# A change to a kernel

A Trainium2 kernel in raw Bass. Each change is traced through the code before it is run; then its result is given, and at the end why.

## The inputs

From the reference program:

~~~python
kernel_name = 'mk_seq_postln_d1_jaxref_r8_03d467'
~~~

The reference program's inputs, by name, type and shape:

~~~text
L0_attn_x: float32 [1, 2048, 128]
L0_attn_W_in: float32 [784, 128]
L0_attn_dt_W: float32 [16, 16]
L0_attn_dt_b: float32 [16]
L0_attn_A_log: float32 [16]
L0_attn_D_param: float32 [16]
L0_attn_W_out: float32 [128, 128]
L0_attn_norm_w: float32 [128]
L0_ffn_keys: float32 [16, 128]
L0_ffn_w1: float32 [16, 512, 128]
L0_ffn_b1: float32 [16, 512]
L0_ffn_w2: float32 [16, 128, 512]
L0_ffn_b2: float32 [16, 128]
L0_ffn_rw: float32 [16, 128]
L0_ffn_rb: float32 [16]
~~~

## The kernel

This version passes the check below. Parts that the changes do not touch are left out, as marked.

~~~python
from contextlib import ExitStack
import numpy as np
import concourse.bass as bass
from concourse import mybir
ALU = mybir.AluOpType
ACT = mybir.ActivationFunctionType
AX_X = mybir.AxisListType.X
F32 = mybir.dt.float32
BF16 = mybir.dt.bfloat16
I32 = mybir.dt.int32
U32 = mybir.dt.uint32
P = 128
D = 128
S = 2048
NT = S // P
H, HD, NS = 16, 8, 16
Q = 64
NC = P // Q
# ... lines 19 to 26 stand in the diff
NP = NT // 2
NA, NB = 4, 10
NF, NM = S * TOPK // P, E // 2
# ... lines 30 to 41 left out
EPS_LN, EPS_RMS = 1e-5, 1e-6
# ... lines 43 to 69 left out
def run_steps(eng, body, n, unroll, lo, last, top=None, first=0):
    hi = lo + (n - lo) // unroll * unroll
# ... lines 72 to 84 left out
def wait_apart(eng, waits, past, past_value):
    waits = [(sem, v if isinstance(v, int) else eng.to_reg(v)) for sem, v in waits]
    eng.wait_ge(past, past_value)
    for sem, v in waits:
        eng.wait_ge(sem, v)
def const_table():
# ... lines 91 to 110 left out
    at, out, n = {}, [], 0
    for k, v in cols.items():
        at[k] = (n, n + v.shape[1])
        n += v.shape[1]
# ... lines 115 to 121 stand in the diff
        return np.broadcast_to(v[None, :], (P, v.shape[0]))
    same = (p // Q) == (np.arange(P)[None] // Q)
    decay = same * ((p <= np.arange(P)[None]) * 1.0 - 0.5)
# ... lines 125 to 132 stand in the diff
        def sb(name, shape, dt=F32):
            return ctx.enter_context(nc.sbuf_tensor(name, shape, dt))
        def sem(name):
            return ctx.enter_context(nc.semaphore(name))
# ... lines 137 to 143 stand in the diff
        rows_all = sb("rows_all", [P, NT, ROW])
        ones, chunk = sb("ones", [P, P]), sb("chunk", [P, 2, P])
        winT = sb("winT", [D, 768])
        woutT = sb("woutT", [D, D])
        wonat, woutn = sb("wonat", [D, D]), sb("woutn", [D, DE])
        kT = sb("kT", [D, 2, E])
        kw, idkw = sb("kw", [D, E]), sb("idkw", [D, DE])
# ... lines 151 to 157 left out
        def view(*shape):
            n = int(np.prod(shape))
            a = shared[:, used[0]:used[0] + n]
            used[0] += n
            if len(shape) > 1:
# ... lines 163 to 172 stand in the diff
        fBz = sb("fBz", [P, NT, NC, H])
        ts, gs = (sb(n, [P, NT * NC, H]) for n in ("ts", "gs"))
        gm, ghalf = sb("gm", [P, NP, CP + 1, 4]), sb("ghalf", [P, NT * NC * 2, 4])
        gmx = sb("gmx", [P, NP, 4 * HD * (CP + 1)])
        hx = sb("hx", [P, 4 * HD * (CP + 1) + CP * NP])
        before = sb("before", [P, P], BF16)
# ... lines 179 to 181 left out
        def two(name, shape, dt=F32):
            return ring(2, name, shape, dt)
        sc01 = [view(H, Q) for i in range(2)]
        cbd = [view(2, NC, HR * Q) for i in range(2)]
# ... lines 186 to 192 stand in the diff
        yr, yg, yT = (two(n, [P, NC, D]) for n in ("yr", "yg", "yT"))
        ysq = sb("ysq", [P, NC, D])
        ss, lns, rs, lnv, rv, rw, xq, nmr = (two(n, [P, NC]) for n in ("ss", "lns", "rs", "lnv", "rv", "rw", "xq", "nmr"))
        bn, mv = two("bn", [P, NC, 6]), two("mv", [P, NC, 2])
# ... lines 197 to 243 left out
        bank = [psum[k][:, i * 512:(i + 1) * 512] for k in ("0", "1", "2", "34", "5", "67") for i in range(len(k))]
# ... lines 245 to 261 left out
        def c(name):
            return cst[:, at[name][0]:at[name][1]]
# ... lines 264 to 282 stand in the diff
                 "xz_dve ds_dve h_dve sm0_dve sm1_dve ys_dve y_dve yg_dve res_dve mv_dve x2_dve xq_dve kl_dve nm_dve lg_dve "
                 "mx_dve ix_dve gd_dve oh_dve pk_dve pl_dve base_dve ohs_dve sli_dve gr_dve gate_dve "
                 "cb_act bd_act b_act yit_act sq_act lns_act rs_act yt_act lnv_act rv_act x2_act pk_act e_act ge_act")
        s1 = {n: sem(n) for n in names.split()}
        sent, sent2 = sems("sent", TOPK), sems("sent_late", TOPK)
        cnt_mm, c2, tb_mm, tab_done = (sem(n) for n in "cnt_mm c2 tb_mm tab_done".split())
        gm_set, c1, tb0_mm, var_dve, rv_pool, ge_pool = (sem(n) for n in "gm_set c1 tb0_mm var_dve rv_pool ge_pool".split())
        names3 = "bt_mm h_mm yb_mm bt_act w1_dve w2_act ht_act yb_dve yw_act c_id id_dve gt_dve"
        s3 = {n: sem(n) for n in names3.split()}
# ... lines 292 to 294 left out
        sf = {n: sem(n) for n in names4.split()}
        y4in, oout = sems("y4in", NG), sem("oout")
# ... lines 297 to 303 stand in the diff
                stage(t)
        def pair(stage, m_, first=0):
            if first <= m_ < NP:
                stage(m_)
        def expert_of(engine, b):
            return expert_at(engine, b.val())
        def expert_at(engine, k):
            _, regs = nc.values_load_multi_w_load_instructions(
                tbi[0:1, 0, bass.ds(k, 1)], engines=[engine], min_val=0,
                max_val=E - 1, skip_runtime_bounds_check_because="the table holds counts cut to E - 1")
            return regs[0]
        @block.sync
        def _(sp):
# ... lines 317 to 329 stand in the diff
            sp.dma_start(w1s[:, :, 0:F + FB], d["w1T"]).then_inc(ld["w1"], 16)
            sp.dma_start(w1s[:, :, F + FB:WB], d["b2"].partition_broadcast(P).rearrange("p (e f) -> p e f", e=E)
                         ).then_inc(ld["b2"], 16)
            sp.dma_start(w2s[:], d["w2T"]).then_inc(ld["w2"], 16)
            sp.wait_ge(tab_done, 1)
            sp.wait_ge(s1["yi_mm"], NT - 2)
            for k in range(TOPK):
                sp.wait_ge(sent[k], 16 * 2 * EARLY)
            def rows_in(s):
# ... lines 339 to 341 left out
                if b.peeled and b.off == NE:
                    sp.wait_ge(tab_done, 2)
                    for k in range(TOPK):
                        sp.wait_ge(sent2[k], 16 * (NT - 2 * EARLY))
# ... lines 346 to 362 left out
            for g in range(NG):
                sp.wait_ge(sf["o_fin"], g + 1)
                for s in range(2):
                    sp.dma_start(d["out"].rearrange("(g s q i) d -> g s i q d", g=NG, s=2, q=NC)[g, s],
                                 o4[g][s * Q:(s + 1) * Q, :, :]).then_inc(oout, 16)
            sp.wait_ge(oout, 16 * 2 * NG)
        @block.tensor
        def _(pe):
            mm = pe.matmul
# ... lines 372 to 421 stand in the diff
                mm(bank[5][:, 32:32 + E], wonat[:, :], idkw[:, D:DE], start=True, stop=True).then_inc(ksq_mm, 1)
            def project(t):
# ... lines 424 to 429 stand in the diff
                    m = pe.transpose(bank[0][:, (j + 1) * P:(j + 2) * P], cb[t % 4][:, 2 + j, :], ident)
                m.then_inc(s1["pj_mm"], 1)
            def project_cb(t):
                after(s1["cb_act"], t)
                after(s1["bd_act"], t)
                pe.wait_ge(ld["win"], 16)
                pe.wait_ge(ld[f"xT{t // 4}"], 16)
                for k, c0 in enumerate((384, 512, 128, 256)):
                    m = mm(bank[2][:, k * P:(k + 1) * P], winT[:, c0:c0 + P], xT_all[:, t * P:(t + 1) * P],
                           start=True, stop=True)
                m.then_inc(s1["cbt_mm"], 1)
            def scores(t):
                after(s1["sm0_dve"], t)
                after(s1["sm1_dve"], t)
# ... lines 444 to 449 stand in the diff
                        for r, b in enumerate(score_banks):
                            rows = slice(r * HR * NS, (r + 1) * HR * NS)
                            m = mm(bank[b][q * Q:(q + 1) * Q, j * P:(j + 1) * P], c_[rows, 2 + j, q * Q:(q + 1) * Q],
# ... lines 453 to 473 stand in the diff
                for j in range(2):
                    for q in range(NC):
                        for s in range(2):
                            m = mm(bank[5][s * Q:(s + 1) * Q, q * D + j * 64:q * D + (j + 1) * 64],
# ... lines 478 to 480 left out
            def y_intra(t):
# ... lines 482 to 489 left out
                for a in (0, 2, 1, 3):
                    if a < 2:
                        pe.wait_ge(s1[f"sm{a}_dve"], t + 1)
# ... lines 493 to 497 left out
            def y_back(m_):
                pick = ident.rearrange("p (c z q w) -> p q c z w", c=4, z=2, q=NC)[:, :, :, 0, :]
                pe.wait_ge(s1["yit_act"], 2 * m_ + 2)
                for a in range(4):
                    for s in range(2):
                        y = bank[5][s * Q:(s + 1) * Q, 0:NC * D].rearrange("p (q a c w) -> p q a c w", q=NC, a=4, c=4)
                        m = mm(y[:, :, a, :, :], yiT[s][:, a * Q:(a + 1) * Q], pick, start=False, stop=(a == 3),
                               skip_group_check=True)
                m.then_inc(s1["y_mm"], 1)
            def skip_products(m_):
                if m_ == 0:
                    pe.wait_ge(wxd_done, 1)
                    pe.wait_ge(wo_done0, 2)
                for q in range(NC):
                    mm(bank[5][:, 256 + q * D:256 + (q + 1) * D], xTp[:, 2 * m_ + q, :], wxd[:, :], start=False, stop=True,
# ... lines 513 to 519 stand in the diff
                for q in range(NC):
                    m = pe.transpose(late[:, q * D:(q + 1) * D], yg[m_ % 2][:, q, :], ident)
                m.then_inc(s1["yt_mm"], 1)
            def out_product(m_):
                if m_ == 0:
                    pe.wait_ge(wo_done0, 2)
                    pe.wait_ge(ld["idn"], 16)
# ... lines 527 to 551 left out
            pe.wait_ge(ld["dtlow"], 16)
            mm(bank[5][:, 0:H], dtlow[:, 0:D], dtlow[:, D:D + H], start=True, stop=True).then_inc(wc_mm, 1)
# ... lines 554 to 577 stand in the diff
                mm(early_tab.rearrange("p (k b) -> p k b", k=2), ones[:, :], dg[:, 0:2, 0:NE], start=True, stop=True
                   ).then_inc(tb0_mm, 1)
# ... lines 580 to 621 left out
            def expert_out(b):
                u = b.slot(2)
                if b.mixed():
# ... lines 625 to 628 left out
                    for f in range(FB):
                        for h in range(2):
                            m = mm(out_bank(u)[h * HB:(h + 1) * HB, :], hT[u][:, f * P + h * HB:f * P + (h + 1) * HB],
                                   w2d[u][:, f, :] if h else w2s[:, bass.ds(ex, 1), f, :], start=(f == 0), stop=(f == FB - 1),
                                   skip_group_check=True)
# ... lines 634 to 706 left out
        def _(ve):
            tt, ts_, stt = ve.tensor_tensor, ve.tensor_scalar, ve.scalar_tensor_tensor
            def after(done, n):
                if n > 0:
                    ve.wait_ge(done, n)
            def by_head(a):
                return a.rearrange("p (h w) -> p h w", h=H)
            def skip_weights(_):
                ve.wait_ge(ld["win"], 16)
                tt(wxd[:].rearrange("p (h w) -> p h w", h=H), winT[:, 0:D].rearrange("p (h w) -> p h w", h=H),
                   sm("D_param").unsqueeze(2).broadcast_to([P, H, HD]), ALU.mult).then_inc(wxd_done, 1)
# ... lines 718 to 726 stand in the diff
            def router_bias(_):
                ve.wait_ge(ksq_mm, 2)
                tt(kb[:], sm("rb"), bank[5][:, 16:16 + E], ALU.subtract).then_inc(kb_done, 1)
            def out_weights(_):
                ve.wait_ge(ld["wout"], 16)
                ts_(woutn[:, 0:D], woutT[:], sm("norm_w"), None, ALU.mult).then_inc(wo_done0, 1)
            def out_keys(_):
                ve.wait_ge(ksq_mm, 2)
                ts_(woutn[:, D:DE], bank[5][:, 32:32 + E], sm("norm_w"), None, ALU.mult).then_inc(wo_done0, 1)
            def row_constants(_):
                ve.wait_ge(ld["cst"], 16)
# ... lines 738 to 768 stand in the diff
                m.then_inc(ts_dve, 1)
                k0, k1 = max(lo * NC - 1, 0), hi * NC - 1
                ve.wait_ge(ts_dve, g + 1)
# ... lines 772 to 778 stand in the diff
                m.then_inc(fB_dve, 1)
            def take_x(t):
                ve.wait_ge(fB_dve, 1 + (t >= NA) + (t >= NB))
                ve.wait_ge(s1["pj_mm"], t + 1)
                after(s1["yi_mm"], t - 3)
                tt(xz[t % 4][:].rearrange("p (h q w) -> p q h w", h=H, q=NC),
                   by_head(bank[0][:, 0:D]).unsqueeze(1).broadcast_to([P, NC, H, HD]),
                   fBz[:, t, :, :].unsqueeze(3).broadcast_to([P, NC, H, HD]), ALU.mult).then_inc(s1["xz_dve"], 1)
            def new_states(m_):
                ve.wait_ge(s1["st_mm"], 2 * m_ + 2)
                ve.wait_ge(gm_pool, 1 + (m_ >= 1) + (m_ >= NP // 2))
# ... lines 790 to 797 left out
            def causal(t, r):
# ... lines 799 to 801 left out
                tt(sc[t % 4][:, r * HH:(r + 1) * HH, :].rearrange("p (b h) i -> p b h i", b=2),
                   two_banks.rearrange("p b (h i) -> p b h i", h=H // 4),
                   sm("causal").unsqueeze(1).unsqueeze(1).broadcast_to([P, 2, H // 4, Q]), ALU.mult).then_inc(s1[f"sm{r}_dve"], 1)
            def causal0(t):
                causal(t, 0)
# ... lines 807 to 813 stand in the diff
                   bank[5][:, 0:NC * D].rearrange("p (q h w) -> p q h w", q=NC, h=H),
                   fC[:, :, m_, :].unsqueeze(3).broadcast_to([P, NC, H, HD]), ALU.mult).then_inc(s1["ys_dve"], 1)
            def y_add(m_):
# ... lines 817 to 829 stand in the diff
                for q in range(NC):
                    m = ve.bn_stats(bn[m_ % 2][:, q, :], out_rows(q))
# ... lines 832 to 849 left out
            def square_sums(m_):
                root_of_var(m_)
                if m_ == NP - 1:
                    tt(rw[m_ % 2][:], rv[m_ % 2][:], rv[m_ % 2][:], ALU.mult).then_inc(rw_dve, 1)
# ... lines 854 to 894 left out
            def next_base(m_):
                now = c("ebase") if m_ == 0 else base[m_ % 2][:]
                tt(base[(m_ + 1) % 2][:], late[:, 320:320 + E], now, ALU.add).then_inc(s1["base_dve"], 1)
            def place(m_):
# ... lines 899 to 901 left out
                tt(pos[m_ % 2][:], late[:, 288:288 + NC * E].rearrange("p (q e) -> p q e", q=NC),
                   now.unsqueeze(1).broadcast_to([P, NC, E]), ALU.add).then_inc(s1["pl_dve"], 1)
# ... lines 904 to 911 left out
            def gates(m_):
# ... lines 913 to 918 left out
                ve.reciprocal(gr[m_ % 2][:], gsum[m_ % 2][:]).then_inc(s1["gr_dve"], 1)
                ve.wait_ge(s1["gr_dve"], m_ + 1)
# ... lines 921 to 964 stand in the diff
            def early_shift():
                ve.wait_ge(c1, 1)
                ts_(nbi[:, 0, :], cnti[:], 7, None, ALU.arith_shift_right).then_inc(c1, 1)
# ... lines 968 to 970 left out
            def early_scan():
                ve.wait_ge(c1, 3)
                ve.tensor_tensor_scan(cum[:], ones[:, 0:E], nbf[:, 0, :], 0.0, ALU.mult, ALU.add).then_inc(c1, 1)
            def early_cut():
                ve.wait_ge(c1, 4)
                ts_(fulls[:, 1:E + 1], cum[:], float(NE), None, ALU.min).then_inc(c1, 1)
            def early_place():
                ve.wait_ge(c1, 5)
                ts_(cmp_[:], fulls[:, 1:E + 1], c("part"), None, ALU.is_le).then_inc(c1, 1)
                tt(ae[:], fulls[:, 1:E + 1], fulls[:, 0:E], ALU.subtract).then_inc(c1, 1)
            def early_expert():
                ve.wait_ge(c1, 6)
                ve.tensor_reduce(ev[:], cmp_[:], AX_X, ALU.add).then_inc(c1, 1)
                tt(cnb[:], cmp_[:], fulls[:, 1:E + 1], ALU.mult).then_inc(c1, 1)
# ... lines 985 to 988 left out
            def early_rows():
                ve.wait_ge(c1, 10)
                stt(out=t2[:], in0=ib[:], scalar=-float(P), in1=c("part_rows"), op0=ALU.mult, op1=ALU.add).then_inc(c1, 1)
            def early_row():
                ve.wait_ge(c1, 11)
                stt(out=lo_[:], in0=ev[:], scalar=float(S), in1=t2[:], op0=ALU.mult, op1=ALU.add).then_inc(c1, 1)
            def early_diag():
# ... lines 996 to 998 left out
                ts_(dg[:, 1, 0:NE], ident[:, 0:NE], lo_[:, 0:1], None, ALU.mult).then_inc(c1, 1)
# ... lines 1000 to 1003 left out
            def last_var():
                ve.wait_ge(s1["mv_dve"], NP)
                ve.wait_ge(s1["rv_act"], NP - 1)
                ts_(lnv[(NP - 1) % 2][:], mv[(NP - 1) % 2][:, :, 1], sm("eps")[:, 1:2], None, ALU.add).then_inc(var_dve, 1)
            for s in range(1, NP):
# ... lines 1009 to 1015 left out
                pair(gates, s - 3)
                if s == EARLY + 2:
# ... lines 1018 to 1023 stand in the diff
                if s == EARLY + 2:
                    early_scan()
                pair(res_moments, s - 2)
                pair(slots, s - 3)
                tile(take_x, 2 * s + 1, first=3)
# ... lines 1029 to 1034 stand in the diff
                tile(causal1, 2 * s)
                tile(causal0, 2 * s)
                pair(best, s - 2)
                pair(y_scale, s - 1)
                pair(below_best, s - 2)
                pair(y_add, s - 1)
                if s == EARLY + 2:
                    early_place()
                if s == EARLY + 2:
# ... lines 1044 to 1184 left out
            def out_bias(b):
# ... lines 1186 to 1195 left out
                tt(yb[u][:], out_bank(u), w1c[b.slot(RB)][:, F + FB:WB], ALU.add).then_inc(s3["yb_dve"], 1)
            def step3(s):
                for fn, lag in ((ids, 0), (take_w1, -1), (row_ids, 2), (out_bias, 2)):
                    if s.back(lag).live(NBLK):
                        fn(s.back(lag))
# ... lines 1201 to 1206 stand in the diff
            place(5)
            gated(6)
# ... lines 1209 to 1213 left out
            ve.wait_ge(ld["w1"], 16)
            ve.wait_ge(ld["b2"], 16)
            ve.wait_ge(s1["yi_mm"], NT - 2)
# ... lines 1217 to 1292 left out
            def sums(g):
                ve.wait_ge(y4in[g], 16)
                tt(s4[g], y4[g][:, :, 0:D], y4[g][:, :, D:2 * D], ALU.add).then_inc(sf["c_fin"], 1)
# ... lines 1296 to 1315 left out
        def _(ac):
            act, cp = ac.activation, ACT.Copy
# ... lines 1318 to 1348 stand in the diff
                ac.wait_ge(s1["h_dve"], m_ + 1)
                after(s1["yc_mm"], m_ - 1)
# ... lines 1351 to 1355 left out
            def cb_copy(t):
                after(s1["yc_mm"], (t - 2) // 2)
                after(s1["sc_mm"], t - 3)
                ac.wait_ge(s1["cbt_mm"], t + 1)
                act(cb[t % 4].rearrange("p k t -> p (k t)"), bank[2][:, :], cp).then_inc(s1["cb_act"], 1)
            def block_diag(t):
                ac.wait_ge(s1["cbt_mm"], t + 1)
                after(s1["sc_mm"], t - 1)
                for h in range(HR):
                    m = act(cbd[t % 2][:, :, :, h * Q:(h + 1) * Q],
                            bank[2][:, 0:2 * P].rearrange("p (j q i) -> p j q i", j=2, q=NC), cp, scale=sm("head2")[:, h:h + 1])
# ... lines 1367 to 1374 stand in the diff
                act(yiT[t % 2][:], turned_y, cp).then_inc(s1["yit_act"], 1)
            def square(m_):
# ... lines 1377 to 1382 left out
            def log_ms(m_):
                ac.wait_ge(s1["sq_act"], m_ + 1)
                after(s1["rs_act"], m_ - 1)
                act(lns[m_ % 2][:], ss[m_ % 2][:], ACT.Ln, scale=1.0 / D, bias=sm("eps")[:, 0:1]).then_inc(s1["lns_act"], 1)
            def inv_rms(m_):
                ac.wait_ge(s1["lns_act"], m_ + 1)
                after(s1["yg_dve"], m_ - 1)
                act(rs[m_ % 2][:], lns[m_ % 2][:], ACT.Exp, scale=-0.5).then_inc(s1["rs_act"], 1)
            def yT_copy(m_):
                ac.wait_ge(s1["yt_mm"], m_ + 1)
                after(s1["wo_mm"], m_ - 1)
                act(yT[m_ % 2][:].rearrange("p q d -> p (q d)"), late[:, 0:NC * D], cp).then_inc(s1["yt_act"], 1)
            def log_var(m_):
                ac.wait_ge(s1["mv_dve"], m_ + 1)
                after(s1["rv_act"], m_ - 1)
                act(lnv[m_ % 2][:], mv[m_ % 2][:, :, 1], ACT.Ln, bias=sm("eps")[:, 1:2]).then_inc(s1["lnv_act"], 1)
            def inv_dev(m_):
# ... lines 1400 to 1403 left out
                act(rw[m_ % 2][:], lnv[m_ % 2][:], ACT.Exp, scale=-1.0).then_inc(s1["rv_act"], 1)
            def rows_normed(m_):
                ac.wait_ge(s1["nm_dve"], m_ + 1)
                ac.wait_ge(s1["lg_dve"], m_ + 1)
                for q in range(NC):
                    m = act(rows_all[:, 2 * m_ + q, 0:D], out_rows(q), ACT.Identity, scale=rv[m_ % 2][:, q:q + 1],
                            bias=nmr[m_ % 2][:, q:q + 1])
                m.then_inc(s1["x2_act"], 1)
            def ids_packed(m_):
                ac.wait_ge(s1["ix_dve"], m_ + 1)
                act(rows_all[:, 2 * m_:2 * m_ + 2, RA:RI], i8[m_ % 2][:, :, 0:TOPK], cp).then_inc(s1["pk_act"], 1)
            def gate_exp(m_):
                ac.wait_ge(s1["gd_dve"], m_ + 1)
                after(s1["gate_dve"], m_ - 1)
# ... lines 1418 to 1454 stand in the diff
                tile(yiT_copy, 2 * s - 1)
                pair(rows_normed, s - 2)
# ... lines 1457 to 1460 left out
                if s < NP - 1:
                    pair(square, s - 1, first=0)
                tile(cb_copy, 2 * s + 2, first=4)
                if s < NP - 1:
# ... lines 1465 to 1473 stand in the diff
                tile(cb_copy, 2 * s + 3, first=5)
                if s < NP - 1:
                    pair(states_out, s, first=1)
# ... lines 1477 to 1480 left out
            def bt_copy(b):
# ... lines 1482 to 1484 left out
                act(xbT[b.slot(2)][:], turned_rows(), cp).then_inc(s3["bt_act"], 1)
            def gelu(b):
# ... lines 1487 to 1497 left out
                for f in range(FB):
                    m = act(hT[u][:, f * P:(f + 1) * P], hidden_bank(u)[:, f * P:(f + 1) * P], ACT.Gelu,
                            bias=w[:, F + f:F + f + 1])
# ... lines 1501 to 1554 left out
            def shifted(g):
                ac.wait_ge(sf["sh_fin"], g + 1)
                for t in range(GT):
                    at_t = g * GT + t
                    m = act(o4[g][:, t, :], bank[g][:, t * D:(t + 1) * D], ACT.Identity, scale=rv4[:, at_t:at_t + 1],
                            bias=sh4[:, at_t:at_t + 1])
# ... lines 1561 to 1568 left out
        def _(po):
# ... lines 1570 to 1621 left out
                po.tensor_tensor(of_chunks, of_chunks, sm("head16").unsqueeze(1).broadcast_to([P, k1 - k0, H]),
                                 ALU.mult).then_inc(gm_set, 1)
# ... lines 1624 to 1671 left out
def kernel(**inputs):
# ... lines 1673 to 1678 left out
    win = a["L0_attn_W_in"]
# ... lines 1680 to 1702 left out
~~~

## The check

Each version is built for the chip and then run in the instruction-level simulator with its race detector on. The run must end, and the outputs must be finite and agree with the reference within bounds. A version can fail by a data race, a semaphore race, a deadlock, NaN or inf, wrong values, a read of memory that it has not written, or a refusal by the build. The simulator fills memory that was never written with NaN and refuses most reads of bytes that still belong to an earlier tile.

## Change 1, to the kernel above

~~~diff
--- before.py
+++ after.py
@@ -19,8 +19,7 @@
 HH = H // 2
 CP = 2 * NC
 HR = H // 8
-ZG = 4
-NZ = -(-NT // ZG)
+XG = 4
 DE = D + 16
 E, TOPK, F = 16, 4, 512
 FB = F // P
@@ -115,7 +114,7 @@
         out.append(v.astype(np.float32))
     return at, np.ascontiguousarray(np.concatenate(out, 1))
 SMALL = {"dt_b": (0, 16), "A_log": (16, 32), "D_param": (32, 48), "rb": (48, 64), "norm_w": (64, 65), "eps": (65, 67),
-         "decay": (67, 195), "causal": (195, 259), "head2": (259, 261), "head16": (261, 277)}
+         "decay": (67, 195), "causal": (195, 259), "head2": (259, 261), "head16": (261, 277), "dt_bT": (277, 278)}
 def small_table(dt_b, a_log, d_param, rb, norm_w):
     p = np.arange(P)[:, None]
     def rep(v):
@@ -125,8 +124,9 @@
     causal = (p % Q <= np.arange(Q)[None]) * 1.0
     head2 = (p % (HR * NS) // NS == np.arange(HR)[None]) * 1.0
     head16 = (p // NS == np.arange(H)[None] % HH) * 1.0
+    dt_bt = np.tile(np.concatenate([dt_b, np.zeros(H)]), 4)[:, None]
     return np.concatenate([rep(dt_b), rep(a_log), rep(d_param), rep(rb), norm_w[:, None],
-                           rep(np.array([EPS_RMS, EPS_LN])), decay, causal, head2, head16], 1).astype(np.float32)
+                           rep(np.array([EPS_RMS, EPS_LN])), decay, causal, head2, head16, dt_bt], 1).astype(np.float32)
 def block_and_moe(nc, d, debug=None):
     at, _ = const_table()
     with ExitStack() as ctx:
@@ -137,7 +137,7 @@
         def sems(name, n):
             return [sem(f"{name}{i}") for i in range(n)]
         cst = sb("cst", [P, at["of_half"][1]])
-        small = sb("small", [P, SMALL["head16"][1]])
+        small = sb("small", [P, SMALL["dt_bT"][1]])
         dtlow = sb("dtlow", [16, D + 16])
         xT_all = sb("xT_all", [D, S])
         xTp = sb("xTp", [D, NT, P])
@@ -163,10 +163,10 @@
                 names = " ".join("abcd"[:len(shape)])
                 a = a.rearrange(f"p ({names}) -> p {names}", **dict(zip("abcd", shape)))
             return a
-        wdt = sb("wdt", [D, H])
+        wdt = sb("wdt", [D, 2 * H])
+        dtT = sb("dtT", [P, XG * P])
         wxd = sb("wxd", [D, D])
-        sil_all = sb("sil_all", [P, NT, D])
-        dtu, dta, dts, dA = (sb(n, [P, NT, H]) for n in ("dtu", "dta", "dts", "dA"))
+        dta, dts, dA = (sb(n, [P, NT, H]) for n in ("dta", "dts", "dA"))
         expA = sb("expA", [P, H])
         fC = sb("fC", [P, NC, NP, H])
         fE = sb("fE", [P, NT, H])
@@ -186,7 +186,9 @@
         used[0] = 4096
         cb = [view(4, P) for i in range(4)]
         sc = sc01 + [view(H, Q) for i in range(2)]
-        bs = two("bs", [P, H * NS])
+        bz = sb("bz", [P, 4, H * NS + D])
+        ez = sb("ez", [P, NC, D])
+        sil = two("sil", [P, NC, D])
         xz = ring(4, "xz", [P, NC * D])
         yiT = two("yiT", [P, NC * D])
         hs = two("hs", [P, CP, 2, D // 2])
@@ -264,19 +266,21 @@
         def sm(name):
             return small[:, SMALL[name][0]:SMALL[name][1]]
         ident = c("ident")
-        Z_BANKS, DT_BANKS = (6, 1, 3, 4), (6, 1)
-        def decay_sums(g):
-            return bank[5][:, P:2 * P] if g == 0 else bank[1][:, 0:2 * (NB - NA) * H]
+        dt_turned = bank[6][:, :].rearrange("p (t h) -> p t h", t=NT)[:, :, 0:H]
+        decay_sums = bank[3][:, 0:2 * NT * H]
         def chunk_totals(g, k):
-            w = (NA, NB - NA, NT - NB)[g] * H
-            return bank[7][:, k * w:(k + 1) * w] if g == 0 else bank[1][:, (2 + k) * w:(3 + k) * w]
+            lo, hi = GROUPS[g]
+            return bank[1][:, k * NT * H + lo * H:k * NT * H + hi * H]
+        def z_of(m_):
+            return bz[:, 2 * m_ % 4:2 * m_ % 4 + 2, H * NS:H * NS + D]
         ld = {k: sem("ld_" + k) for k in "cst small dtlow xT0 xT1 xT2 xT3 win wout won k idn w1 w2 b2".split()}
         zero_set, zero_out = sem("zero_set"), sem("zero_out")
-        z_mm, sil_act, wxd_done, xTp_pool = sem("z_mm"), sem("sil_act"), sem("wxd_done"), sem("xTp_pool")
-        wc_mm, wc_cp, dtp_mm, dec_mm, dta_dve, exp_act, ln_act, expa_act = (
-            sem(n) for n in "wc_mm wc_cp dtp_mm dec_mm dta_dve exp_act ln_act expa_act".split())
-        dtu_dve, dts_dve, dA_dve, ts_dve, gs_dve, fE_act, fC_act, gx_act, fB_dve, gm_pool = (
-            sem(n) for n in "dtu_dve dts_dve dA_dve ts_dve gs_dve fE_act fC_act gx_act fB_dve gm_pool".split())
+        wxd_done, xTp_pool = sem("wxd_done"), sem("xTp_pool")
+        z_act, z_dve = sem("z_act"), sem("z_dve")
+        wc_mm, wc_cp, dtp_mm, dec_mm, dtc_dve, dtc_exp_act, ln_act, expa_act = (
+            sem(n) for n in "wc_mm wc_cp dtp_mm dec_mm dtc_dve dtc_exp_act ln_act expa_act".split())
+        dts_dve, dA_dve, ts_dve, gs_dve, fE_act, fC_act, gx_act, fB_dve, gm_pool = (
+            sem(n) for n in "dts_dve dA_dve ts_dve gs_dve fE_act fC_act gx_act fB_dve gm_pool".split())
         ksq_done, ksq_mm, kb_done, wo_done0, set_dve, ones_dve, bf_done, kw_dve, hs_set, gsum_dve, rw_dve, turn_set = (
             sem(n) for n in "ksq_done ksq_mm kb_done wo_done0 set_dve ones_dve bf_done kw_dve hs_set gsum_dve rw_dve turn_set".split())
         names = ("cbt_mm pj_mm st_mm sc_mm yc_mm yi_mm y_mm yt_mm wo_mm pos_mm "
@@ -297,7 +301,6 @@
         block = ctx.enter_context(nc.Block())
         LINKS_DG = 15
         N3, LO3 = NBLK + 2, (NE + 7) // 4 * 4
-        DT_GROUPS = ((0, NA), (NA, NT))
         GROUPS = ((0, NA), (NA, NB), (NB, NT))
         def tile(stage, t, first=0):
             if first <= t < NT:
@@ -317,13 +320,13 @@
             def load(k, dst, src):
                 sp.dma_start(dst, src).then_inc(ld[k], 16)
             load("dtlow", dtlow[:], d["dtlow"])
+            for g in range(2, 4):
+                load(f"xT{g}", xT_all[:, g * 4 * P:(g + 1) * 4 * P], d["xT"][:, g * 4 * P:(g + 1) * 4 * P])
+            load("idn", idkw[:, 0:D], d["consts"][:, at["ident"][0]:at["ident"][1]])
             load("k", kT[:], d["kT"])
             load("win", winT[:], d["winT"])
-            for g in range(2, 4):
-                load(f"xT{g}", xT_all[:, g * 4 * P:(g + 1) * 4 * P], d["xT"][:, g * 4 * P:(g + 1) * 4 * P])
-            for k, dst, src in (("cst", cst, "consts"), ("wout", woutT, "woutT"), ("won", wonat, "wout")):
+            for k, dst, src in (("won", wonat, "wout"), ("wout", woutT, "woutT"), ("cst", cst, "consts")):
                 load(k, dst[:], d[src])
-            load("idn", idkw[:, 0:D], d["consts"][:, at["ident"][0]:at["ident"][1]])
             sp.wait_ge(zero_set, 1)
             sp.dma_start(xrows.rearrange("(e r) w -> r e w", e=E)[0:P, :, :],
                          zrow[:].unsqueeze(1).broadcast_to([P, E, ROW])).then_inc(zero_out, 16)
@@ -372,50 +375,45 @@
             def after(done, n):
                 if n > 0:
                     pe.wait_ge(done, n)
-            def dt_products(g):
-                lo, hi = DT_GROUPS[g]
-                if g == 1:
-                    pe.wait_ge(sil_act, 2)
-                for t in range(lo, hi):
-                    if t % 4 == 0:
-                        pe.wait_ge(ld[f"xT{t // 4}"], 16)
-                    m = mm(bank[DT_BANKS[g]][:, t * H:(t + 1) * H], xT_all[:, t * P:(t + 1) * P], wdt[:, :], start=True, stop=True)
+            def dt_products(_):
+                for h in range(2):
+                    for g in range(4):
+                        if h == 0:
+                            pe.wait_ge(ld[f"xT{g}"], 16)
+                        m = mm(bank[7 - 3 * h][32 * g:32 * g + 32, 0:2 * P], wdt[:, :],
+                               xT_all[:, (2 * g + h) * 2 * P:(2 * g + h + 1) * 2 * P], start=True, stop=True, skip_group_check=True)
+                    m.then_inc(dtp_mm, 1)
+            def dt_turns(_):
+                pe.wait_ge(ld["idn"], 16)
+                for j in range(4):
+                    if j == 0:
+                        pe.wait_ge(dtc_exp_act, 1)
+                    if j == 2:
+                        pe.wait_ge(dtc_dve, 1)
+                    m = pe.transpose(bank[6][:, :].rearrange("p (g j h) -> p g j h", g=4, j=4)[:, :, j, :], dtT[:, j * P:(j + 1) * P],
+                                     idkw[:, 0:D])
                 m.then_inc(dtp_mm, 1)
-            def decays(g):
-                lo, hi = GROUPS[g]
-                w = (hi - lo) * H
-                dAg = dA[:, lo:hi, :].rearrange("p t h -> p (t h)")
-                by_pair = dA[:, lo:hi, :].rearrange("p (m s) h -> p m s h", s=2)
-                pe.wait_ge(dA_dve, 1 + (g > 0))
-                if g == 2:
-                    pe.wait_ge(fE_act, 2)
-                    pe.wait_ge(fC_act, 2)
-                    pe.wait_ge(ts_dve, 2)
-                mm(decay_sums(g)[:, 0:w], sm("decay"), dAg, start=True, stop=True)
+            def decays(_):
+                w = NT * H
+                dAf = dA[:].rearrange("p t h -> p (t h)")
+                by_pair = dA[:].rearrange("p (m s) h -> p m s h", s=2)
+                pe.wait_ge(dA_dve, 1)
+                mm(decay_sums[:, 0:w], sm("decay"), dAf, start=True, stop=True).then_inc(dec_mm, 1)
                 for k in range(2):
-                    mm(chunk_totals(g, k), chunk[:, k, :], dAg, start=True, stop=True)
+                    m = mm(bank[1][:, k * w:(k + 1) * w], chunk[:, k, :], dAf, start=True, stop=True)
+                m.then_inc(dec_mm, 1)
+                pe.wait_ge(fE_act, 1)
                 for s in range(2):
                     for q in range(NC):
-                        m = mm(decay_sums(g)[s * Q:(s + 1) * Q, w + q * w // 2:w + (q + 1) * w // 2].rearrange(
+                        m = mm(decay_sums[s * Q:(s + 1) * Q, w + q * w // 2:w + (q + 1) * w // 2].rearrange(
                             "p (m h) -> p m h", h=H), sm("decay")[:, q * Q:(q + 1) * Q], by_pair[:, :, s, :],
                             start=True, stop=True, skip_group_check=True)
                 m.then_inc(dec_mm, 1)
             def key_sums(_):
                 pe.wait_ge(kw_dve, 1)
                 mm(bank[5][:, 16:16 + E], ones[:, :], kw[:, :], start=True, stop=True).then_inc(ksq_mm, 1)
-            def z_products(g):
-                if g == 0:
-                    pe.wait_ge(ld["win"], 16)
-                    pe.wait_ge(dtu_dve, 1)
-                for k in range(g * ZG, min(g * ZG + ZG, NT)):
-                    pe.wait_ge(xTp_pool, k // 4 + 1)
-                    m = mm(bank[Z_BANKS[g]][:, (k - g * ZG) * D:(k - g * ZG + 1) * D], xTp[:, k, :], winT[:, 640:768],
-                           start=True, stop=True)
-                m.then_inc(z_mm, 1)
             def key_squares(_):
                 pe.wait_ge(ksq_done, 1)
-                pe.wait_ge(fE_act, 1)
-                pe.wait_ge(fC_act, 1)
                 pe.wait_ge(ld["won"], 16)
                 mm(bank[5][:, 16:16 + E], ones[:, :], ksq[:, :], start=True, stop=True)
                 pe.wait_ge(kw_dve, 2)
@@ -424,6 +422,8 @@
                 after(s1["b_act"], t)
                 pe.wait_ge(s1["cb_act"], t + 1)
                 mm(bank[0][:, 0:D], xT_all[:, t * P:(t + 1) * P], winT[:, 0:D], start=True, stop=True)
+                pe.wait_ge(xTp_pool, t // XG + 1)
+                mm(bank[0][:, 3 * P:3 * P + D], xTp[:, t, :], winT[:, 640:768], start=True, stop=True)
                 if t == 0:
                     pe.wait_ge(ld["cst"], 16)
                 for j in range(2):
@@ -444,6 +444,9 @@
                 pe.wait_ge(s1["cb_act"], t + 1)
                 pe.wait_ge(s1["bd_act"], t + 1)
                 after(s1["ds_dve"], (t + 1) // 2)
+                if t == 0:
+                    pe.wait_ge(fE_act, 1)
+                    pe.wait_ge(fC_act, 1)
                 c_ = cb[t % 4]
                 for j in range(2):
                     for q in range(NC):
@@ -453,21 +456,16 @@
                                    cbd[t % 2][rows, j, q, :], start=True, stop=True, skip_group_check=True)
                 m.then_inc(s1["sc_mm"], 1)
             def states(t):
-                if t == 0:
-                    pe.wait_ge(ts_dve, 1)
                 pe.wait_ge(s1["b_act"], t + 1)
                 after(s1["sm1_dve"], t)
                 after(s1["ds_dve"], t // 2)
                 for g in range(2 * H // 4):
                     j, r = divmod(g, 4)
                     to = states_at[r * HR * NS:(r + 1) * HR * NS, j * Q:(j + 1) * Q].rearrange("p (a s x) -> p a s x", a=2, s=2)
-                    m = mm(to[:, :, t % 2, :], bs[t % 2][:, g * 32:(g + 1) * 32],
+                    m = mm(to[:, :, t % 2, :], bz[:, t % 4, g * 32:(g + 1) * 32],
                            xz[t % 4][:, g * 32:(g + 1) * 32].rearrange("p (a x) -> p a x", a=2), start=True, stop=True, skip_group_check=True)
                 m.then_inc(s1["st_mm"], 1)
             def y_cross(m_):
-                if m_ == 0:
-                    pe.wait_ge(fE_act, 1)
-                    pe.wait_ge(fC_act, 1)
                 pe.wait_ge(s1["e_act"], m_ + 1)
                 pe.wait_ge(s1["cb_act"], 2 * m_ + 2)
                 pe.wait_ge(s1["yit_act"], 2 * m_ + 2)
@@ -513,7 +511,6 @@
                        skip_group_check=True)
             def y_transpose(m_):
                 if m_ == 0:
-                    pe.wait_ge(fC_act, 3)
                     pe.wait_ge(ts_dve, 3)
                 pe.wait_ge(s1["yg_dve"], m_ + 1)
                 after(s1["base_dve"], m_)
@@ -554,24 +551,18 @@
             pe.wait_ge(wc_cp, 1)
             pe.wait_ge(ld["small"], 16)
             pe.wait_ge(ones_dve, 1)
+            dt_products(0)
             key_sums(0)
-            dt_products(0)
-            for g in range(NZ - 2):
-                z_products(g)
+            dt_turns(0)
+            project_cb(0)
+            key_squares(0)
+            project(0)
             decays(0)
-            for g in range(NZ - 2, NZ):
-                z_products(g)
-            project_cb(0)
-            dt_products(1)
-            project(0)
             project_cb(1)
             states(0)
             scores(0)
-            decays(1)
             project(1)
             project_cb(2)
-            decays(2)
-            key_squares(0)
             states(1)
             def early_blocks():
                 pe.wait_ge(c1, 13)
@@ -718,9 +709,10 @@
             def router_weights(_):
                 ve.wait_ge(ld["k"], 16)
                 tt(ksq[:], kT[:, 0, :], kT[:, 0, :], ALU.mult).then_inc(ksq_done, 1)
-            def router_keys(_):
+            def router_sums(_):
                 ve.wait_ge(ld["k"], 16)
                 stt(out=kw[:], in0=kT[:, 0, :], scalar=2.0, in1=kT[:, 1, :], op0=ALU.mult, op1=ALU.add).then_inc(kw_dve, 1)
+            def router_keys(_):
                 ve.wait_ge(ksq_mm, 1)
                 stt(out=idkw[:, D:DE], in0=bank[5][:, 16:16 + E], scalar=-1.0 / D, in1=kw[:], op0=ALU.mult,
                     op1=ALU.add).then_inc(kw_dve, 1)
@@ -738,31 +730,20 @@
                 ve.tensor_copy(before[:], c("before"))
                 ve.tensor_copy(ones16[:], ones[:]).then_inc(bf_done, 1)
                 ve.tensor_copy(rows_all[:, :, RI:RG], c("tokid").rearrange("p (t k) -> p t k", t=NT))
-            def dt_inputs(g):
-                lo, hi = DT_GROUPS[g]
-                n = hi - lo
-                ve.wait_ge(dtp_mm, g + 1)
-                tt(dtu[:, lo:hi, :], bank[DT_BANKS[g]][:, lo * H:hi * H].rearrange("p (t h) -> p t h", t=n),
-                   sm("dt_b").unsqueeze(1).broadcast_to([P, n, H]), ALU.add).then_inc(dtu_dve, 1)
-                ve.wait_ge(dtu_dve, g + 1)
-                stt(out=dta[:, lo:hi, :], in0=dtu[:, lo:hi, :], scalar=-1.0, in1=dtu[:, lo:hi, :], op0=ALU.mult,
-                    op1=ALU.min).then_inc(dta_dve, 1)
-            def dt_steps(g):
-                lo, hi = DT_GROUPS[g]
-                n = hi - lo
-                ve.wait_ge(ln_act, g + 1)
-                stt(out=dts[:, lo:hi, :], in0=dtu[:, lo:hi, :], scalar=0.0, in1=dta[:, lo:hi, :], op0=ALU.max,
+            def dt_copy(_):
+                ve.wait_ge(dtp_mm, 2)
+                ts_(dtT[:, 2 * P:4 * P], bank[4][:, 0:2 * P], sm("dt_bT"), None, ALU.add).then_inc(dtc_dve, 1)
+            def dt_steps(_):
+                ve.wait_ge(ln_act, 1)
+                stt(out=dts[:], in0=dt_turned, scalar=0.0, in1=dta[:], op0=ALU.max,
                     op1=ALU.add).then_inc(dts_dve, 1)
-                ve.wait_ge(dts_dve, g + 1)
+                ve.wait_ge(dts_dve, 1)
                 ve.wait_ge(expa_act, 1)
-                stt(out=dA[:, lo:hi, :], in0=dts[:, lo:hi, :], scalar=-1.0,
-                    in1=expA[:].unsqueeze(1).broadcast_to([P, n, H]), op0=ALU.mult, op1=ALU.mult).then_inc(dA_dve, 1)
+                stt(out=dA[:], in0=dts[:], scalar=-1.0, in1=expA[:].unsqueeze(1).broadcast_to([P, NT, H]), op0=ALU.mult,
+                    op1=ALU.mult).then_inc(dA_dve, 1)
             def chunk_sums(g):
                 lo, hi = GROUPS[g]
-                ve.wait_ge(dec_mm, g + 1)
-                if g > 0:
-                    ve.wait_ge(fE_act, g + 1)
-                    ve.wait_ge(fC_act, g + 1)
+                ve.wait_ge(dec_mm, 2)
                 tq = ts[:].rearrange("p (t q) h -> p t q h", q=NC)
                 for q in range(NC):
                     m = ve.tensor_copy(tq[:, lo:hi, q, :], chunk_totals(g, q).rearrange("p (t h) -> p t h", h=H))
@@ -772,7 +753,7 @@
                 tt(gs[:, k0:k1, :], ts[:, k0:k1, :], ts[:, k0 + 1:k1 + 1, :], ALU.add).then_inc(gs_dve, 1)
             def input_factors(g):
                 lo, hi = GROUPS[g]
-                ve.wait_ge(fE_act, g + 1)
+                ve.wait_ge(fE_act, 1)
                 for q in range(NC):
                     r = slice(q * Q, (q + 1) * Q)
                     m = tt(fBz[r, lo:hi, q, :], dts[r, lo:hi, :], fE[r, lo:hi, :], ALU.mult)
@@ -807,7 +788,7 @@
             def causal1(t):
                 causal(t, 1)
             def y_scale(m_):
-                ve.wait_ge(fC_act, 1 + (m_ >= NA // 2) + (m_ >= NB // 2))
+                ve.wait_ge(fC_act, 1)
                 ve.wait_ge(s1["y_mm"], m_ + 1)
                 after(s1["sq_act"], m_ - 1)
                 tt(yr[m_ % 2][:].rearrange("p q (h w) -> p q h w", h=H),
@@ -817,13 +798,19 @@
                 ve.wait_ge(s1["ys_dve"], m_ + 1)
                 y = yr[m_ % 2][:].rearrange("p q d -> p (q d)")
                 tt(y, y, bank[5][:, 256:256 + NC * D], ALU.add).then_inc(s1["y_dve"], 1)
+            def z_cut(m_):
+                ve.wait_ge(s1["b_act"], 2 * m_ + 2)
+                ts_(ez[:], z_of(m_), -80.0, None, ALU.max).then_inc(z_dve, 1)
+            def z_silu(m_):
+                ve.wait_ge(z_act, 3 * m_ + 3)
+                tt(sil[m_ % 2][:], z_of(m_), ez[:], ALU.mult).then_inc(z_dve, 1)
             def gated(m_):
                 ve.wait_ge(s1["rs_act"], m_ + 1)
-                ve.wait_ge(sil_act, (2 * m_ + 1) // ZG + 1)
+                ve.wait_ge(z_dve, 2 * m_ + 2)
                 after(s1["yt_mm"], m_ - 1)
                 for q in range(NC):
                     m = stt(out=yg[m_ % 2][:, q, :], in0=yr[m_ % 2][:, q, :], scalar=rs[m_ % 2][:, q:q + 1],
-                            in1=sil_all[:, 2 * m_ + q, :], op0=ALU.mult, op1=ALU.mult)
+                            in1=sil[m_ % 2][:, q, :], op0=ALU.mult, op1=ALU.mult)
                 m.then_inc(s1["yg_dve"], 1)
             def res_stats(m_):
                 ve.wait_ge(s1["wo_mm"], m_ + 1)
@@ -921,44 +908,45 @@
                 tt(rows_all[:, 2 * m_:2 * m_ + 2, RG:ROW], ge[m_ % 2][:], gr[m_ % 2][:].unsqueeze(2).broadcast_to([P, NC, TOPK]),
                    ALU.mult).then_inc(s1["gate_dve"], 1)
             ve.memset(turned_y, 0.0).then_inc(turn_set, 1)
+            ve.memset(ones[:], 1.0).then_inc(set_dve, 1)
+            ve.memset(wdt[:, H:2 * H], 0.0)
             for k in range(2):
                 ve.memset(chunk[:, k, :], 0.0).then_inc(set_dve, 1)
-            ve.memset(ones[:], 1.0).then_inc(set_dve, 1)
             ve.memset(zrow[:], 0.0).then_inc(zero_set, 1)
-            ve.memset(fBz[:], 0.0).then_inc(set_dve, 1)
-            ve.wait_ge(set_dve, 2)
+            ve.wait_ge(wc_mm, 1)
+            ve.tensor_copy(wdt[:, 0:H], bank[5][:, 0:H]).then_inc(wc_cp, 1)
+            ve.wait_ge(set_dve, 3)
             for k in range(2):
                 m = ve.memset(chunk[k * Q:(k + 1) * Q, k, :], 1.0)
             m.then_inc(ones_dve, 1)
-            ve.wait_ge(wc_mm, 1)
-            ve.tensor_copy(wdt[:], bank[5][:, 0:H]).then_inc(wc_cp, 1)
-            router_keys(0)
+            ve.memset(fBz[:], 0.0).then_inc(set_dve, 1)
             ve.memset(fulls[:, 0:1], 0.0)
             ve.memset(pen[:, 0:NE], 0.0)
             ve.memset(gs[:, NT * NC - 1, :], 0.0).then_inc(set_dve, 1)
             ve.wait_ge(ld["small"], 16)
-            skip_weights(0)
-            dt_inputs(0)
+            dt_copy(0)
+            router_sums(0)
+            router_keys(0)
             router_weights(0)
             dt_steps(0)
-            dt_inputs(1)
+            skip_weights(0)
+            out_weights(0)
             input_factors(0)
             take_x(0)
-            dt_steps(1)
-            out_weights(0)
             chunk_sums(0)
-            causal1(0)
-            input_factors(1)
-            chunk_sums(1)
-            causal0(0)
-            take_x(1)
-            row_constants(0)
-            chunk_sums(2)
-            input_factors(2)
             router_bias(0)
             out_keys(0)
+            causal1(0)
+            causal0(0)
+            input_factors(1)
+            take_x(1)
+            chunk_sums(1)
+            chunk_sums(2)
+            z_cut(0)
             new_states(0)
             carry(0)
+            input_factors(2)
+            row_constants(0)
             def early_units():
                 ve.wait_ge(s1["base_dve"], EARLY)
                 tt(cnti[:], base[EARLY % 2][:], c("ebase"), ALU.subtract).then_inc(c1, 1)
@@ -1018,6 +1006,7 @@
                     early_shift()
                 tile(causal0, 2 * s - 1)
                 pair(carry, s - 1, first=1)
+                pair(z_silu, s - 1)
                 if s == EARLY + 2:
                     early_float()
                 pair(res_stats, s - 2)
@@ -1029,6 +1018,7 @@
                 pair(square_sums, s - 2)
                 pair(neg_means, s - 2)
                 pair(key_bias, s - 2)
+                pair(z_cut, s)
                 if s == EARLY + 2:
                     early_cut()
                 pair(logits, s - 2)
@@ -1201,6 +1191,7 @@
             def moe(b):
                 step3(Step(0, 4, b, True))
             new_states(7)
+            z_silu(7)
             carry(7)
             causal1(15)
             causal0(15)
@@ -1318,31 +1309,36 @@
             def after(done, n):
                 if n > 0:
                     ac.wait_ge(done, n)
-            def softplus_parts(g):
-                lo, hi = DT_GROUPS[g]
-                ac.wait_ge(dta_dve, g + 1)
-                act(dta[:, lo:hi, :], dta[:, lo:hi, :], ACT.Exp).then_inc(exp_act, 1)
-                ac.wait_ge(exp_act, g + 1)
-                act(dta[:, lo:hi, :], dta[:, lo:hi, :], ACT.Ln, bias=ones[:, 0:1]).then_inc(ln_act, 1)
-            def input_decay(g):
-                lo, hi = GROUPS[g]
-                w = (hi - lo) * H
-                ac.wait_ge(dec_mm, g + 1)
-                act(fE[:, lo:hi, :].rearrange("p t h -> p (t h)"), decay_sums(g)[:, 0:w], ACT.Exp, scale=-1.0).then_inc(fE_act, 1)
-            def output_decay(g):
-                lo, hi = GROUPS[g]
-                w = (hi - lo) * H
-                act(fC[:, :, lo // 2:hi // 2, :], decay_sums(g)[:, w:2 * w].rearrange("p (q m h) -> p q m h", q=NC, h=H),
-                    ACT.Exp).then_inc(fC_act, 1)
+            def dt_copy(_):
+                ac.wait_ge(dtp_mm, 1)
+                act(dtT[:, 0:2 * P], bank[7][:, 0:2 * P], ACT.Identity, bias=sm("dt_bT")).then_inc(dtc_exp_act, 1)
+            def softplus_parts(_):
+                ac.wait_ge(dtp_mm, 3)
+                act(dta[:], dt_turned, ACT.Abs).then_inc(dtc_exp_act, 1)
+                ac.wait_ge(dtc_exp_act, 2)
+                act(dta[:], dta[:], ACT.Exp, scale=-1.0).then_inc(dtc_exp_act, 1)
+                ac.wait_ge(dtc_exp_act, 3)
+                act(dta[:], dta[:], ACT.Ln, bias=ones[:, 0:1]).then_inc(ln_act, 1)
+            def input_decay(_):
+                ac.wait_ge(dec_mm, 1)
+                act(fE[:].rearrange("p t h -> p (t h)"), decay_sums[:, 0:NT * H], ACT.Exp, scale=-1.0).then_inc(fE_act, 1)
+            def output_decay(_):
+                ac.wait_ge(dec_mm, 3)
+                act(fC[:], decay_sums[:, NT * H:2 * NT * H].rearrange("p (q m h) -> p q m h", q=NC, h=H), ACT.Exp).then_inc(fC_act, 1)
             def chunk_decay(g):
                 lo, hi = GROUPS[g]
                 k0, k1 = max(lo * NC - 1, 0), hi * NC - (g < 2)
                 ac.wait_ge(gs_dve, g + 1)
                 act(gs[:, k0:k1, :], gs[:, k0:k1, :], ACT.Exp, scale=0.5).then_inc(gx_act, 1)
-            def silu(g):
-                ac.wait_ge(z_mm, g + 1)
-                n = min(ZG, NT - g * ZG)
-                act(sil_all[:, g * ZG:g * ZG + n, :].rearrange("p k d -> p (k d)"), bank[Z_BANKS[g]][:, 0:n * D], ACT.Silu).then_inc(sil_act, 1)
+            def z_exp(m_):
+                ac.wait_ge(z_dve, 2 * m_ + 1)
+                act(ez[:], ez[:], ACT.Exp, scale=-1.0).then_inc(z_act, 1)
+            def z_log(m_):
+                ac.wait_ge(z_act, 3 * m_ + 1)
+                act(ez[:], ez[:], ACT.Ln, bias=ones[:, 0:1]).then_inc(z_act, 1)
+            def z_gate(m_):
+                ac.wait_ge(z_act, 3 * m_ + 2)
+                act(ez[:], ez[:], ACT.Exp, scale=-1.0).then_inc(z_act, 1)
             def states_out(m_):
                 if m_ == 0:
                     ac.wait_ge(hs_set, 1)
@@ -1367,8 +1363,9 @@
                 m.then_inc(s1["bd_act"], 1)
             def take_b(t):
                 ac.wait_ge(s1["xz_dve"], t + 1)
-                after(s1["st_mm"], t - 1)
-                act(bs[t % 2][:], bank[0][:, 128:384], cp).then_inc(s1["b_act"], 1)
+                after(s1["st_mm"], t - 3)
+                after(z_dve, 2 * ((t - 2) // 2))
+                act(bz[:, t % 4, :], bank[0][:, 128:512], cp).then_inc(s1["b_act"], 1)
             def yiT_copy(t):
                 ac.wait_ge(s1["yi_mm"], t + 1)
                 after(s1["y_mm"], t // 2)
@@ -1418,37 +1415,33 @@
                 for q in range(NC):
                     m = act(ge[m_ % 2][:, q, :], gd[m_ % 2][:, q, :], ACT.Exp, accum_out=gsum[m_ % 2][:, q:q + 1])
                 m.then_inc(s1["ge_act"], 1)
-            ac.dma_start(xT_all[:, 0:4 * P], d["xT"][:, 0:4 * P]).then_inc(ld["xT0"], 16)
+            for g in range(2):
+                ac.dma_start(xT_all[:, g * 4 * P:(g + 1) * 4 * P], d["xT"][:, g * 4 * P:(g + 1) * 4 * P]).then_inc(ld[f"xT{g}"], 16)
             ac.dma_start(small[:], d["small"]).then_inc(ld["small"], 16)
-            ac.dma_start(xT_all[:, 4 * P:8 * P], d["xT"][:, 4 * P:8 * P]).then_inc(ld["xT1"], 16)
             ac.preload_act_table_set("natural_log_exp_and_others")
             ac.wait_ge(ld["small"], 16)
             act(expA[:], sm("A_log"), ACT.Exp).then_inc(expa_act, 1)
-            ac.wait_ge(set_dve, 3)
+            ac.wait_ge(set_dve, 1)
+            dt_copy(0)
             softplus_parts(0)
-            for g in range(NZ):
-                silu(g)
-            ac.preload_act_table_set("natural_log_exp_and_others")
+            cb_copy(0)
             input_decay(0)
-            cb_copy(0)
             block_diag(0)
-            softplus_parts(1)
+            output_decay(0)
+            take_b(0)
             cb_copy(1)
-            take_b(0)
+            chunk_decay(0)
             block_diag(1)
-            chunk_decay(0)
-            input_decay(1)
-            output_decay(1)
-            output_decay(0)
+            take_b(1)
             chunk_decay(1)
             cb_copy(2)
-            take_b(1)
-            input_decay(2)
-            output_decay(2)
             chunk_decay(2)
             states_out(0)
+            z_exp(0)
             block_diag(2)
+            z_log(0)
             yiT_copy(0)
+            z_gate(0)
             take_b(2)
             cb_copy(3)
             for s in range(1, NP):
@@ -1465,9 +1458,12 @@
                     pair(log_ms, s - 1, first=0)
                 if s < NP - 1:
                     pair(inv_rms, s - 1, first=0)
+                pair(z_exp, s, first=1)
                 tile(block_diag, 2 * s + 2, first=4)
+                pair(z_log, s, first=1)
                 if s < NP - 1:
                     pair(yT_copy, s - 1, first=0)
+                pair(z_gate, s, first=1)
                 if s < NP - 1:
                     tile(yiT_copy, 2 * s, first=2)
                 tile(take_b, 2 * s + 2, first=4)
~~~

### Trace

1. Inventory.
 - Constants: ZG, NZ, DT_GROUPS go and XG=4 arrives. `dt_bT` extends `small` to 278 columns.
 - Buffers: wdt is 32 wide. dtT, bz (4 slots of 384), ez (one slot) and sil (two slots) arrive; sil_all, dtu and bs go.
 - PSUM: dt rows in banks 7 and 4, turned dt in bank 6, decay sums in bank 3, chunk totals in bank 1, z in bank 0[384:512].
 - Semaphores: dtp_mm reaches 3 and dec_mm reaches 3. dtc_dve, dtc_exp_act, z_act and z_dve are new.
 - SP and ACT loads are reordered; `idn` comes earlier.
 - PE: dt_products and decays are rewritten, dt_turns arrives, z_products goes, project adds the z matmul, states reads bz, and some waits move.
 - DVE: dt_copy, z_cut and z_silu arrive; the set-up is reordered. In the loop, z_silu(s-1) follows carry and z_cut(s) follows key_bias(s-2).
 - ACT: softplus is rewritten; z_exp, z_log and z_gate are added; take_b copies 384 columns.

2. Do the dt tokens land right? Group g, half h takes columns from `(2 * g + h) * 2 * P`, so dtT column block j of row group g is tile 4g+j. The transpose writes at (4g+j)*32 and `dt_turned` reads 32-wide slots cut to H. Output partitions start at 0/32/64/96, which are legal column tiles. The upper 16 wdt columns are memset before the copy that raises wc_cp. The bias column is dt_b plus zeros, four times, 128 rows. The layout agrees.

3. Set-up memsets: set_dve is now ones=1, chunk=2 and 3, fBz=4, gs=5. `ve.wait_ge(set_dve, 3)` covers the chunk clears and ACT's wait of 1 covers ones. The total of 5 is unchanged.

4. PSUM bank sharing. The Trainium skill's PSUM page makes any two engines on one bank and quadrant at once an error.
 - Bank 7 is read by ACT after dtp_mm 1 while PE writes bank 4.
 - Bank 4 is read by DVE after dtp_mm 2.
 - Bank 6 is read by ACT, then by DVE after ln_act.
 - Bank 3's second half is written only after `pe.wait_ge(fE_act, 1)`.
 - Bank 1 is read by DVE after dec_mm 2, and y_transpose keeps ts_dve 3.
 - scores(0) waits fE_act 1 and fC_act 1 before banks 3, 4, 6 and 7.
 - key_squares rewrites bank 5 after ksq_done, which DVE raises after router_keys' read.
 These close. Whether an unprinted name lives in bank 0[384:512] cannot be read off.

5. Set-up progress: PE reaches key_sums, needing kw_dve 1; DVE gives it after dt_copy, which needs dtp_mm 2, already issued. ACT's softplus needs dtp_mm 3 and follows its own dt_copy. decays needs dA_dve 1 (after ln_act), then fE_act 1 from input_decay, after cb_copy(0). No cycle.

6. bz and sil reuse. take_b(4) rewrites slot 0: st_mm≥1 (states(0) done) and z_dve≥2 (z_silu(0) done). take_b(15) needs z_dve≥12, which is z_silu(5), the pair of tile 11. DVE alternates cut(0), silu(0), cut(1), …, cut(7), silu(7), so counts 2m+1 and 2m+2 match. z_cut(s) rewrites ez behind its wait for b_act 2s+2, and take_b(2s+1) waits for take_x(2s+1), which DVE issues after z_silu(s-1). sil[1] at z_silu(7) was last needed by gated(5), with gated(6) still to come from slot 0. Safe.

7. Value: z·exp(−ln(1+exp(−max(z,−80)))) is silu; exp(80) is about 5.5e34, finite in fp32.

8. Loop progress. Could z_cut(s) wait on an ACT instruction that waits on DVE work behind z_cut(s)? `ve.wait_ge(s1["b_act"], 2 * m_ + 2)` needs take_b(2s+1). Its place on ACT must be located. Before the loop stand take_b(0), (1) and (2); the printed loop has `tile(take_b, 2 * s + 2, first=4)`. So take_b(3) must be issued in iteration 1 and before take_b(4): take_b(4) needs take_x(4), which needs project(4), which waits b_act 4. The stretch from `pair(square, s - 1, first=0)` to take_b(2s+2) is printed without it. The loop opens with `tile(yiT_copy, 2 * s - 1)` and `pair(rows_normed, s - 2)`, then four lines are left out. take_b(2s+1) can only stand in those four, after rows_normed(s-2).

9. Run it.
 - s=1: rows_normed(-1) is skipped, so take_b(3) runs, b_act reaches 4, and z_cut(1) passes. take_b(4) closes ACT's iteration with b_act 5.
 - s=2: ACT meets rows_normed(0), which has `ac.wait_ge(s1["lg_dve"], m_ + 1)`, so lg_dve≥1. DVE's order is key_bias(0), `pair(z_cut, s)`, then `pair(logits, s - 2)`. z_cut(2) needs b_act≥6, i.e. take_b(5), which sits behind rows_normed(0) on ACT. logits(0) sits behind z_cut(2) on DVE.
 The Trainium skill's PSUM page calls the ScalarE and VectorE queues strict FIFO, so neither can pass the other.

10. Does something earlier than logits raise lg_dve? The body of logits is left out. The printed name list has separate kl_dve and nm_dve beside lg_dve, and rows_normed waits nm_dve separately from lg_dve. That makes logits the raiser by name. In the version before the change DVE had no b_act wait there, so logits(0) was reachable and no cycle existed.

11. After the loop, z_silu(7) precedes carry(7) and waits z_act 24 from z_gate(7); this lies beyond the stop. No earlier data race or unwritten read was found.

12. Forecast: DVE stops at z_cut(2) with b_act at 5, ACT stops at rows_normed(0) with lg_dve at 0, on every schedule, and PE, Pool and SP starve behind them. The remaining doubt is the unprinted increment of lg_dve. A deadlock is expected.

Verdict before the run: it deadlocks (chance of passing: 8 in 100).

### Result

The version deadlocked.

~~~text
DeadlockException: Deadlock detected!
simulate(): machine quiescent with 8 timeline(s) still parked — deadlock:
  Core 0: ACT waits for DVE, DVE waits for ACT.
  The program has branches, so an instruction said to be still to come may never run.
  Core 0: ACT is stuck at I-7088 (Activation, kernel.py:1406): lg_dve (Sem174) is 0 and must be >= 1. DVE I-4891 (TensorScalarPtr, kernel.py:856) would add 1, but comes 3 instructions after I-4887, where DVE is stuck; 7 more instructions would add to it.
  Core 0: DVE is stuck at I-4887 (TensorScalarPtr, kernel.py:803): b_act (Sem188) is 5 and must be >= 6. ACT I-7097 (Activation, kernel.py:1368) would add 1, but comes 6 instructions after I-7088, where ACT is stuck; 10 more instructions would add to it.
  Core 0: PE is stuck at I-1389 (EventSemaphore, just before kernel.py:438): bd_act (Sem187) is 5 and must be >= 6. ACT I-7093 (Activation, kernel.py:1361) would add 1, but comes 4 instructions after I-7088, where ACT is stuck; 10 more instructions would add to it.
  Core 0: PL is stuck at I-8388 (EventSemaphore, just before kernel.py:1579): x2_act (Sem196) is 0 and must be >= 1. ACT I-7089 (Activation, kernel.py:1406) would add 1, but comes 1 instruction after I-7088, where ACT is stuck; 5 more instructions would add to it.
  Core 0: SP is stuck at I-69 (EventSemaphore, just before kernel.py:358): tab_done (Sem211) is 0 and must be >= 1. DVE I-5370 (TensorCopy, kernel.py:991) would add 1, but comes 289 instructions after I-4887, where DVE is stuck; 1 more in
~~~

## Trying a fix

Step 9 found this cycle. DVE I-4887 is `z_cut(2)`, wanting `b_act` 6 with 5 there; ACT I-7088 is `rows_normed(0)`, wanting `lg_dve` 1. Each raiser queues behind the other's stop. `logits(s - 2)` must precede `z_cut(s)`. The SP line is cut.

~~~diff
--- before.py
+++ after.py
@@ -1019,8 +1019,8 @@
                 pair(neg_means, s - 2)
                 pair(key_bias, s - 2)
-                pair(z_cut, s)
                 if s == EARLY + 2:
                     early_cut()
                 pair(logits, s - 2)
+                pair(z_cut, s)
                 tile(causal1, 2 * s)
                 tile(causal0, 2 * s)
~~~

`logits(s - 2)` now frees `rows_normed`, after which `take_b(2 * s + 1)` needs only `take_x(2 * s + 1)`, earlier states and `z_silu(s - 2)`, all ahead of `z_cut(s)` on DVE. The `z_dve` and `z_act` counts keep their order, and `ez` is still rewritten after `z_silu(s - 1)`. Remaining risks are a likely wait in the four left-out ACT lines, the tail after the loop, and an unprinted user of bank 0's last quarter that the early stop hid. Chance of passing: 77 in 100.

The patched version passed the check.

The passing run confirms that the moved line ends the cycle; the patched version was not run on a chip. It cures the fault and gives up only `z_cut(s)` ahead of `logits(s - 2)` and, in the trip `s == EARLY + 2`, ahead of `early_cut()`. The three named risks did not show in the check. The fix text's "all ahead of `z_cut(s)` on DVE" is false for the states: `states` is PE code. `take_b` waits for them through `st_mm`.

## Why change 1 failed

The deciding rule is from the Trainium skill's PSUM page: ScalarE and VectorE queues are strict FIFO, so nothing behind a blocked wait can pass it. Before the change, DVE had no wait on `b_act` between `key_bias` and `logits`, so `logits(0)` was reachable. By that rule the failing version would hang on a chip too (not run).

The trace in hindsight. The forecast was right, and by the real cause. Steps 8 to 10 decided it.

Step 9 is false in "take_b(4) closes ACT's iteration": `tile(cb_copy, 2 * s + 3, first=5)` and, for s < NP - 1, `pair(states_out, s, first=1)` follow it; the count of 5 stands.

Steps 8 and 10 rested on left-out lines, the place of take_b(5) and the raiser of lg_dve; the message settles both. Step 4's banks for scores and y_transpose, and step 6's place of gated(5), also rest on left-out lines. The failing run leaves them open; the patched version passed the check with them unchanged.

To carry over. When a stage added to one in-order queue waits for another engine's counter, find the instruction that raises that counter and list what stands ahead of it on its own queue. Then check that none of those waits, directly or through other queues, for something issued behind the new stage, on every loop trip, the first ones with skipped stages included.
